# A change to a kernel

A Trainium2 kernel in raw Bass. Each change is traced through the code before it is run; then its result is given, and at the end why.

## The inputs

From the reference program:

~~~python
kernel_name = 'mk_vit_tower_d1_tok_img768_r4_3629e8'
~~~

The reference program's inputs, by name, type and shape:

~~~text
x: float32 [8, 3, 128, 128]
L0_tok_W: float32 [192, 768]
L0_tok_b: float32 [192]
L0_attn_Wq: float32 [192, 192]
L0_attn_bq: float32 [192]
L0_attn_Wk: float32 [192, 192]
L0_attn_bk: float32 [192]
L0_attn_Wv: float32 [192, 192]
L0_attn_bv: float32 [192]
L0_attn_Wo: float32 [192, 192]
L0_attn_bo: float32 [192]
L0_ffn_gate_w: float32 [32, 192]
L0_ffn_W1: float32 [32, 192, 512]
L0_ffn_b1: float32 [32, 512]
L0_ffn_W2: float32 [32, 512, 512]
L0_ffn_b2: float32 [32, 512]
L0_ffn_W3: float32 [32, 512, 64]
L0_ffn_b3: float32 [32, 64]
L0_ffn_Wl: float32 [32, 64, 192]
L0_ffn_bl: float32 [32, 192]
~~~

## The kernel

This version passes the check below. Parts that the changes do not touch are left out, as marked.

~~~python
from contextlib import ExitStack
import concourse.bass as bass
from concourse import mybir
F32 = mybir.dt.float32
BF16 = mybir.dt.bfloat16
I32 = mybir.dt.int32
U32 = mybir.dt.uint32
ALU = mybir.AluOpType
ACT = mybir.ActivationFunctionType
AX = mybir.AxisListType
P = 128
TOKENS, D = 512, 192
TILES = TOKENS // P
SEQ = 64
FEAT = 768
KT = FEAT // P
HEADS, HD = 12, 16
D0, D1 = 128, 64
H0, H1 = D0 // HD, D1 // HD
HP = HEADS // 2
VC = 2 * (HD + 1)
E, HID, BOT = 32, 512, 64
HT = HID // P
UNITS = E // 2
CAP = 64
EXTRA = 2 * TOKENS // CAP
NOWHERE = float(1 << 20)
RING = 4
W1C, W2C, W3C = 3 * HID, 2 * HT * HID, 2 * HT * BOT
LO, HI = W1C, W2C + W3C + D
WC = LO + HI
EPS = 1e-5
LAG = 3.0
(AT_LN1, AT_XNT, AT_QKV, AT_BIAS, AT_ROPE, AT_QKT, AT_SCORES, AT_SOFT, AT_PT, AT_VALUES, AT_ATT,
 AT_PROJECT, AT_LN2, AT_X2T, AT_GATE, AT_CHOOSE, AT_RANK, AT_SLOT) = (
    2.5, 5, 6, 8.5, 9.5, 12, 15, 16.5, 19, 21, 23, 26, 28, 30, 32, 33, 35, 36)
C_ID, C_TRI, C_CAUS, C_COS, C_SIN, C_M0, C_M1, C_IOTA, C_PAIR = range(9)
C_COLS = [P, P, SEQ, 2 * HD, 2 * HD, H0, H1, E, UNITS]
C_AT = [sum(C_COLS[:i]) for i in range(len(C_COLS) + 1)]
NC_ = C_AT[-1]
def vit_layer(nc, xp_d, wt_d, wqk_d, wv_d, wo_d, gate_d, rows_d, bv_d, consts_d, experts_d,
              b12_d, b3_d, bl_d, out_d):
    slots_d = nc.dram_tensor("slots_d", ((UNITS + EXTRA) * P, D), F32, kind="Internal").ap()
    results_d = nc.dram_tensor("results_d", ((UNITS + EXTRA) * P, D), F32, kind="Internal").ap()
    ctx = ExitStack()
    with ctx:
        def sb(name, shape, dt=F32):
            return ctx.enter_context(nc.sbuf_tensor(name, shape, dt))
        def sem(name):
            return ctx.enter_context(nc.semaphore(name))
        ring = sb("ring", [P, RING, WC])
        cst = sb("cst", [P, NC_])
        def const(i):
            return cst[:, C_AT[i]:C_AT[i + 1]]
        ident = const(C_ID)
        xp = sb("xp", [P, TILES, KT * P])
        wt = sb("wt", [P, KT, D])
# ... lines 58 to 64 left out
        b3 = sb("b3", [P, UNITS])
        bl = sb("bl", [E, D])
        identb = sb("identb", [P, P], BF16)
        causb = sb("causb", [P, H0, SEQ], BF16)
        trib = sb("trib", [P, P], BF16)
        onesb = sb("onesb", [P, P], BF16)
        halfneg = sb("halfneg", [P, 1])
        h = sb("h", [P, TILES, D])
        stats = sb("stats", [P, TILES, 6])
        mv = sb("mv", [P, TILES, 2])
        rstd = sb("rstd", [P, TILES])
        xn = sb("xn", [P, 2, D])
        xnT = sb("xnT", [P, 2, 2, P])
        qkb = sb("qkb", [P, 2, 2 * D])
        rcos = sb("rcos", [P, 2, 2 * D])
        rsin = sb("rsin", [P, 2 * D])
        rot = sb("rot", [P, 2, 2 * D])
        qT = sb("qT", [P, 2, 2, P])
        kx0 = sb("kx0", [P, 2, 2, H0 * SEQ])
        kx1 = sb("kx1", [P, 2, 2, H1 * SEQ])
        vbd = sb("vbd", [P, TILES, 2, HP * VC])
        smax = sb("smax", [P, 2, HEADS])
        ssub = sb("ssub", [P, HEADS * SEQ])
        prob = sb("prob", [P, 2, HEADS * SEQ])
        pT = sb("pT", [P, 2, HP * P])
        rden = sb("rden", [P, 2, HEADS])
        att = sb("att", [P, 2, D])
        attT = sb("attT", [P, 2, 2, P])
        h2 = sb("h2", [P, TILES, D])
        xn2 = sb("xn2", [P, TILES, D])
        xn2T = sb("xn2T", [P, 2, 2, P])
        lg = sb("lg", [P, TILES, E])
        s4 = sb("s4", [P, 8, TILES])
        top = sb("top", [P, TILES, 8])
        topi = sb("topi", [P, TILES, 8], U32)
        topf = sb("topf", [P, TILES, 2])
        oh = sb("oh", [P, TILES, 2, E])
        ohb = sb("ohb", [P, TILES, E], BF16)
        rtmp = kx0[:].rearrange("p a i n -> p (a i n)")
        ohr = rtmp[:, 0:TILES * 2 * E].rearrange("p (t k e) -> p t k e", t=TILES, k=2)
        gs, ge, prb, wd = (rtmp[:, i * P:(i + 1) * P].rearrange("p (t e) -> p t e", e=E) for i in range(2, 6))
        rank2 = sb("rank2", [P, TILES, 2])
        slot2 = sb("slot2", [P, 5, TILES, 2])
# ... lines 108 to 110 left out
        sl = sb("sl", [P, TILES, 2], I32)
        w12 = sb("w12", [P, 2, TILES])
        cnti = sb("cnti", [P, E], I32)
        xtra = sb("xtra", [P, 6, UNITS])
        bext = sb("bext", [P, E])
        xcount = sb("xcount", [1, EXTRA])
        xlist = sb("xlist", [1, EXTRA + 1], I32)
        y0 = prob[:, 0, :].rearrange("p (t d) -> p t d", t=TILES)
        wdT = prob[0:E, 1, 0:TILES * P].rearrange("p (t n) -> p t n", t=TILES)
        xtab = prob[0:1, 1, TILES * P:TILES * P + EXTRA * UNITS].rearrange("p (j u) -> p j u", j=EXTRA)
        blank = sb("blank", [P, D])
        xs = kx1[:].rearrange("p a i n -> p (a i n)")[:, 0:RING * D].rearrange("p (s c) -> p s c", s=RING)
        after_wt = wt[:].rearrange("p k d -> p (k d)")
        xm = after_wt[:, 0:2 * P].rearrange("p (b s) -> p b s", b=2)
        ob = after_wt[:, 2 * P:2 * P + RING * D].rearrange("p (b d) -> p b d", b=RING)
        picked = rtmp[:, 0:2 * TILES * D].rearrange("p (t k d) -> p t k d", t=TILES, k=2)
        xt = sb("xt", [P, 2, P])
        pre1, pre2, hb1, hb2, h1T_, h2T_ = (
            xp[:].rearrange("p t k -> p (t k)")[:, i * HID:(i + 1) * HID] for i in range(6))
        h1T, h2T = (v.rearrange("p (k s) -> p k s", k=HT) for v in (h1T_, h2T_))
        zbd = sb("zbd", [P, P])
        held = sb("held", [1, 1])
        bank = [ctx.enter_context(nc.psum_tensor(f"bank{i}", [P, 512], F32)) for i in range(8)]
        s_xp = [sem(f"s_xp{t}") for t in range(TILES)]
        s_wt, s_cst, s_rows, s_wqkv, s_late = map(sem, ("s_wt", "s_cst", "s_rows", "s_wqkv", "s_late"))
        s_lo = [sem(f"s_lo{i}") for i in range(RING)]
        s_hi = [sem(f"s_hi{i}") for i in range(RING)]
        s_set = sem("s_set")
        s_cast = sem("s_cast")
        s_v = sem("s_v")
        s_blank, s_scat, s_spill, s_out = map(sem, ("s_blank", "s_scat", "s_spill", "s_out"))
        s_xs = [sem(f"s_xs{i}") for i in range(RING)]
        (embedded, h_done, st1, rs1, xn_done, xnt_ps, xnt_done, qk_ps, v_ps, qkb_done, cos_done, v_done,
         rot_done, qt_ps, kt_ps, qt_done, kx1_done, kx0_done, sc_ps, sub_done, exp_done, pt_ps, pt_done,
         pv_ps, att_done, at_ps, at_done, wo_ps, hbo_done, st2, rs2, xn2_done, x2_ps, x2_done,
         lg_ps, lg_done, out_done) = (sem(n) for n in (
             "embedded h_done st1 rs1 xn_done xnt_ps xnt_done qk_ps v_ps qkb_done cos_done v_done "
             "rot_done qt_ps kt_ps qt_done kx1_done kx0_done sc_ps sub_done exp_done pt_ps pt_done "
             "pv_ps att_done at_ps at_done wo_ps hbo_done st2 rs2 xn2_done x2_ps x2_done "
             "lg_ps lg_done out_done").split())
        gsub, gexp, oh_done, rank_ps, rank_read, first_done, slot_done, xlist_done, wd_done, wdt_ps, wdt_done, bl_ps, y0_done = (
            sem(n) for n in ("gsub gexp oh_done rank_ps rank_read first_done slot_done xlist_done wd_done wdt_ps wdt_done "
                             "bl_ps y0_done").split())
        (x_ps, x_done, l1_ps, c1_done, ta_ps, a1_done, g1_done, l2_ps, c2_done, tb_ps, a2_done, g2_done,
# ... lines 155 to 161 left out
        def in_order(stages):
            return [(fn, t) for _, t, fn in sorted(((t * LAG + at, t, fn) for fn, at in stages for t in range(TILES)),
                                                   key=lambda x: x[:2])]
        @block.sync
        def _(sp):
            def load_lo(pair, s):
                sp.dma_start(ring[:, s, 0:LO], experts_d[pair, :, 0:LO]).then_inc(s_lo[s], 16)
            def load_hi(pair, s):
                sp.dma_start(ring[:, s, LO:WC], experts_d[pair, :, LO:WC]).then_inc(s_hi[s], 16)
            def load_rows(unit_, s):
                sp.dma_start(xs[:, s, :], by_unit[:, bass.ds(unit_, 1), :].rearrange("p u c -> p (u c)"))\
                    .then_inc(s_xs[s], 16)
# ... lines 174 to 191 left out
            for u in range(RING):
                load_lo(u, u)
                load_hi(u, u)
                if u == 1:
                    sp.wait_ge(s_set, 10)
                    zeros = blank[:].unsqueeze(1).to_broadcast([P, UNITS, D])
                    sp.dma_start(by_unit[:, 0:UNITS, :], zeros).then_inc(s_blank, 16)
# ... lines 199 to 204 left out
            def store(unit_, s):
                sp.dma_start(results_d.rearrange("(u p) c -> p u c", p=P)[:, bass.ds(unit_, 1), :]
                             .rearrange("p u c -> p (u c)"), ob[:, s, :]).then_inc(s_ob[s], 16)
# ... lines 208 to 226 left out
            for s in range(1, RING):
                sp.wait_ge(o_done, UNITS - RING + 1 + s)
                store(UNITS - RING + s, s)
            with sp.If(extra > 1):
                with sp.Fori(1, extra) as j:
                    pair = sp.value_load(xlist[0:1, bass.ds(j, 1)], min_val=0, max_val=UNITS - 1)
                    sp.wait_ge(o_done, j + UNITS)
# ... lines 234 to 236 left out
                    load_hi(pair, 0)
            with sp.If(extra > 0):
                sp.wait_ge(o_done, extra + UNITS)
                store(extra + (UNITS - 1), 0)
            for t in range(TILES):
                sp.wait_ge(out_done, t + 1)
                sp.dma_start(out_d.rearrange("(t p) d -> p t d", p=P)[:, t, :], y0[:, t, :]).then_inc(s_out, 16)
            sp.wait_ge(s_out, 16 * TILES)
        @block.gpsimd
        def _(pool):
            finished = []
            def done(ins, signal):
                ins.then_inc(signal, 1)
                finished.append(signal)
                pool.wait_ge(signal, finished.count(signal))
            done(pool.memset(vbd[:], 0.0), s_set)
            vr = vbd[:].rearrange("p t i (c v) -> p (t i c) v", v=VC)
            done(pool.memset(vr[0:64, :, HD:HD + 1], 1.0), s_set)
            done(pool.memset(vr[64:P, :, VC - 1:VC], 1.0), s_set)
            done(pool.memset(halfneg[:], -0.5), s_set)
            done(pool.memset(qT[D1:P, :, 1, :], 0.0), s_set)
            done(pool.memset(kx1[D1:P], 0.0), s_set)
            done(pool.memset(blank[:], 0.0), s_set)
            done(pool.memset(onesb[:], 1.0), s_set)
            done(pool.memset(xt[:], 0.0), s_set)
            done(pool.memset(zbd[:], 0.0), s_set)
            for s in range(RING):
                done(pool.memset(held[:], 0.0), s_ob[s])
            def inverse_root(t, stat, ready):
                pool.wait_ge(stat, t + 1)
                done(pool.tensor_scalar(rstd[:, t:t + 1], mv[:, t, 1:2], EPS, None, ALU.add), s_pool)
                done(pool.tensor_tensor(rstd[:, t:t + 1], rstd[:, t:t + 1], halfneg[:], ALU.pow), ready)
            def ln1(t):
                inverse_root(t, st1, rs1)
            def rope_cos(t):
                pool.wait_ge(qkb_done, t + 1)
                if t >= 2:
                    pool.wait_ge(rot_done, t - 1)
                done(pool.tensor_tensor(rcos[:, t % 2, :].rearrange("p (a n d) -> p a n d", a=2, d=HD),
                                   qkb[:, t % 2, :].rearrange("p (a n d) -> p a n d", a=2, d=HD),
                                   const(C_COS).rearrange("p (a d) -> p a d", a=2).unsqueeze(2)
                                   .to_broadcast([P, 2, HEADS, HD]), ALU.mult), cos_done)
            def hbo_add(t):
                pool.wait_ge(xn_done, t + 1)
                done(pool.tensor_tensor(h[:, t, :], h[:, t, :], rows[:, 3 * D:4 * D], ALU.add), hbo_done)
            def ln2(t):
                inverse_root(t, st2, rs2)
            def dispatch(t):
                pool.wait_ge(first_done, t + 1)
                pool.wait_ge(xn2_done, t + 1)
                if t == 0:
                    pool.wait_ge(s_blank, 48)
                for k in range(2):
                    pool.indirect_dma_start(slots_d, bass.IndirectOffsetOnAxis(ap=first_sl[:, t, k:k + 1], axis=0),
                                            xn2[:, t, :], None, bounds_check=UNITS * P - 1, oob_is_err=False)\
                        .then_inc(s_scat, 16)
            pool.wait_ge(s_rows, 16)
# ... lines 294 to 297 left out
            pool.wait_ge(xlist_done, 1)
            extra = pool.value_load(xlist[0:1, EXTRA:EXTRA + 1], min_val=0, max_val=EXTRA)
            with pool.If(extra > 0):
                for t in range(TILES):
                    for k in range(2):
                        pool.indirect_dma_start(slots_d, bass.IndirectOffsetOnAxis(ap=spill_sl[:, t, k:k + 1], axis=0),
                                                xn2[:, t, :], None, bounds_check=(UNITS + EXTRA) * P - 1,
                                                oob_is_err=False).then_inc(s_spill, 16)
            for s in range(1, RING):
                pool.wait_ge(s_ob[s], 1 + 16 * (UNITS // RING))
            pool.wait_ge(s_ob[0], extra * 16 + (1 + 16 * (UNITS // RING)))
            pool.tensor_tensor(held[:], halfneg[0:1, :], halfneg[0:1, :], ALU.add).then_inc(s_pool, 1)
            pool.wait_ge(y0_done, 1)
            for t in range(TILES):
                for k in range(2):
                    pool.indirect_dma_start(picked[:, t, k, :], None, results_d,
                                            bass.IndirectOffsetOnAxis(ap=sl[:, t, k:k + 1], axis=0))\
                        .then_inc(s_pick[t], 16)
        @block.scalar
        def _(act):
            act.wait_ge(s_cst, 16)
            act.activation(identb[:], ident, ACT.Copy)
            act.activation(trib[:], const(C_TRI), ACT.Copy)
            act.activation(causb[:], const(C_CAUS).unsqueeze(1).to_broadcast([P, H0, SEQ]),
                           ACT.Copy).then_inc(s_cast, 1)
            act.wait_ge(s_set, 10)
            def copies(dst, src_bank, t, ready, done):
                act.wait_ge(ready, t + 1)
                act.activation(dst[:, t % 2, 0, :], src_bank[:, 0:P], ACT.Copy)
                act.activation(dst[0:D1, t % 2, 1, :], src_bank[0:D1, P:2 * P], ACT.Copy).then_inc(done, 1)
            def xn_t(t):
                if t >= 2:
                    act.wait_ge(v_ps, t - 1)
                copies(xnT, bank[2], t, xnt_ps, xnt_done)
            def q_t(t):
                if t >= 2:
                    act.wait_ge(sc_ps, t - 1)
                copies(qT, bank[6], t, qt_ps, qt_done)
                for n in range(H1):
                    last = act.activation(
                        kx1[0:D1, t % 2].rearrange("p i (n s) -> p i n s", s=SEQ)[:, :, n, :],
                        bank[6][0:D1, 2 * P:3 * P].rearrange("p (i s) -> p i s", s=SEQ),
                        ACT.Copy, scale=const(C_M1)[0:D1, n:n + 1])
                last.then_inc(kx1_done, 1)
            def exp_s(t):
                if t >= 2:
                    act.wait_ge(pt_ps, t - 1)
                act.wait_ge(sub_done, t + 1)
                act.activation(prob[:, t % 2, :], ssub[:], ACT.Exp).then_inc(exp_done, 1)
            def p_t(t):
                if t >= 2:
                    act.wait_ge(pv_ps, t - 1)
                act.wait_ge(pt_ps, t + 1)
                act.activation(pT[:, t % 2, 0:4 * P], bank[2][:], ACT.Copy)
                act.activation(pT[:, t % 2, 4 * P:6 * P], bank[3][:, 0:2 * P], ACT.Copy).then_inc(pt_done, 1)
            def att_t(t):
                if t >= 2:
                    act.wait_ge(wo_ps, t - 1)
                copies(attT, bank[6], t, at_ps, at_done)
            def xn2_t(t):
                if t >= 2:
                    act.wait_ge(lg_ps, t - 1)
                copies(xn2T, bank[2], t, x2_ps, x2_done)
            for stage, t in in_order([(xn_t, AT_XNT), (q_t, AT_QKT), (exp_s, AT_SOFT), (p_t, AT_PT),
                                      (att_t, AT_ATT), (xn2_t, AT_X2T)]):
                stage(t)
            act.wait_ge(gsub, 1)
            act.activation(ge, gs, ACT.Exp).then_inc(gexp, 1)
            def copy_1(u):
                act.wait_ge(l1_ps, u + 1)
                act.activation(pre1[:], bank[1][:], ACT.Copy).then_inc(c1_done, 1)
            def copy_2(u):
                act.wait_ge(l2_ps, u + 1)
                act.activation(pre2[:], bank[2][:], ACT.Copy).then_inc(c2_done, 1)
            def gelu_1(u):
                act.wait_ge(a1_done, u + 1)
                act.activation(h1T_, hb1[:], ACT.Gelu).then_inc(g1_done, 1)
            def gelu_2(u):
                act.wait_ge(a2_done, u + 1)
                act.activation(h2T_, hb2[:], ACT.Gelu).then_inc(g2_done, 1)
            def unit(u, more):
                copy_2(u)
                if more:
                    copy_1(u + 1)
                gelu_2(u)
                if more:
                    gelu_1(u + 1)
            copy_1(0)
            gelu_1(0)
            with act.Fori(0, UNITS - 1) as u:
                unit(u, True)
            unit(UNITS - 1, False)
            act.wait_ge(xlist_done, 1)
            extra = act.value_load(xlist[0:1, EXTRA:EXTRA + 1], min_val=0, max_val=EXTRA)
            with act.If(extra > 0):
                with act.Fori(0, extra) as j:
                    copy_1(j + UNITS)
                    gelu_1(j + UNITS)
                    copy_2(j + UNITS)
                    gelu_2(j + UNITS)
        @block.vector
        def _(dve):
            chain = [0]
            def link(ins):
                chain[0] += 1
                ins.then_inc(s_v, 1)
                dve.wait_ge(s_v, chain[0])
            def ln1_a(t):
                dve.wait_ge(embedded, t + 1)
                ins = dve.tensor_tensor(h[:, t, :], bank[t % 2][:, 0:D], rows[:, 0:D], ALU.add)
                ins.then_inc(h_done, 1)
                dve.wait_ge(h_done, t + 1)
                link(dve.bn_stats(stats[:, t, :], h[:, t, :]))
                dve.bn_aggr(mv[:, t, :], stats[:, t, :]).then_inc(st1, 1)
            def ln1_b(t):
                dve.wait_ge(rs1, t + 1)
                if t >= 2:
                    dve.wait_ge(xnt_ps, t - 1)
                dve.wait_ge(st1, t + 1)
                dve.tensor_scalar(xn[:, t % 2, :], h[:, t, :], mv[:, t, 0:1], rstd[:, t:t + 1],
                                  ALU.subtract, ALU.mult).then_inc(xn_done, 1)
            def qkv(t):
                dve.wait_ge(qk_ps, t + 1)
# ... lines 421 to 434 left out
            def rope(t):
# ... lines 436 to 447 left out
                if t >= 2:
                    dve.wait_ge(kt_ps, t - 1)
                dve.tensor_tensor(rot[:, t % 2, :], rcos[:, t % 2, :], rsin[:], ALU.add).then_inc(rot_done, 1)
            def keys(t):
                dve.wait_ge(kt_ps, t + 1)
                if t >= 2:
                    dve.wait_ge(sc_ps, t - 1)
                for i in range(2):
                    last = dve.tensor_tensor(
                        kx0[:, t % 2, i, :].rearrange("p (n s) -> p n s", s=SEQ),
                        bank[7][:, i * SEQ:(i + 1) * SEQ].unsqueeze(1).to_broadcast([P, H0, SEQ]),
                        const(C_M0).unsqueeze(2).to_broadcast([P, H0, SEQ]), ALU.mult)
                last.then_inc(kx0_done, 1)
            def scores(t):
# ... lines 462 to 471 left out
                dve.tensor_tensor(out[:, H0:HEADS, :], s1, m[:, H0:HEADS].unsqueeze(2).to_broadcast([P, H1, SEQ]),
                                  ALU.subtract).then_inc(sub_done, 1)
            def attend(t):
                dve.wait_ge(pv_ps, t + 1)
                pv = bank[4][:, 0:HP * VC].rearrange("p (n v) -> p n v", v=HD + 1)
                if t >= 2:
                    dve.wait_ge(at_ps, t - 1)
                link(dve.reciprocal(rden[:, t % 2, :], pv[:, :, HD]))
                dve.tensor_tensor(att[:, t % 2, :].rearrange("p (n d) -> p n d", d=HD), pv[:, :, 0:HD],
                                  rden[:, t % 2, :].unsqueeze(2).to_broadcast([P, HEADS, HD]), ALU.mult)\
                    .then_inc(att_done, 1)
            def ln2_a(t):
                dve.wait_ge(wo_ps, t + 1)
                dve.wait_ge(hbo_done, t + 1)
                link(dve.tensor_tensor(h2[:, t, :], bank[0][:, 0:D], h[:, t, :], ALU.add))
                link(dve.bn_stats(stats[:, t, :], h2[:, t, :]))
                dve.bn_aggr(mv[:, t, :], stats[:, t, :]).then_inc(st2, 1)
            def ln2_b(t):
                dve.wait_ge(rs2, t + 1)
                dve.wait_ge(st2, t + 1)
                dve.tensor_scalar(xn2[:, t, :], h2[:, t, :], mv[:, t, 0:1], rstd[:, t:t + 1],
                                  ALU.subtract, ALU.mult).then_inc(xn2_done, 1)
            iota = const(C_IOTA)
            def choose(t):
                dve.wait_ge(lg_ps, t + 1)
                dve.tensor_copy(lg[:, t, :], bank[5][:, 0:E]).then_inc(lg_done, 1)
                dve.wait_ge(lg_done, t + 1)
                link(dve.max(top[:, t, :], lg[:, t, :]))
                link(dve.max_index(topi[:, t, :], top[:, t, :], lg[:, t, :]))
                link(dve.tensor_copy(topf[:, t, :], topi[:, t, 0:2]))
                link(dve.tensor_tensor(oh[:, t], iota.unsqueeze(1).to_broadcast([P, 2, E]),
                                       topf[:, t, :].unsqueeze(2).to_broadcast([P, 2, E]), ALU.is_equal))
                dve.tensor_tensor(ohb[:, t, :], oh[:, t, 0, :], oh[:, t, 1, :], ALU.add).then_inc(oh_done, 1)
            def place(t):
                dve.wait_ge(rank_ps, t + 1)
                if t == 0:
                    dve.wait_ge(sc_ps, TILES)
                dve.tensor_tensor(ohr[:, t], bank[7][:, 0:E].unsqueeze(1).to_broadcast([P, 2, E]),
                                  oh[:, t], ALU.mult).then_inc(rank_read, 1)
                dve.wait_ge(rank_read, t + 1)
                link(dve.tensor_reduce(rank2[:, t, :], ohr[:, t], AX.X, ALU.add))
                dve.tensor_scalar(slot2[:, 0, t, :], rank2[:, t, :], float(CAP), NOWHERE, ALU.is_ge, ALU.mult)
# ... lines 514 to 518 left out
            dve.wait_ge(s_cst, 16)
            dve.wait_ge(s_set, 10)
            dve.wait_ge(s_wqkv, 96)
            for stage, t in in_order([(ln1_a, AT_LN1), (ln1_b, AT_XNT - 0.5), (qkv, AT_BIAS), (rope, AT_ROPE),
# ... lines 523 to 538 left out
            incl_ = src
            link(dve.tensor_tensor(xtab, incl_[0:1, :].unsqueeze(1).to_broadcast([1, EXTRA, UNITS]),
                                   iota[0:1, 0:EXTRA].unsqueeze(2).to_broadcast([1, EXTRA, UNITS]), ALU.is_le))
            link(dve.tensor_reduce(xcount[:], xtab, AX.X, ALU.add))
            link(dve.tensor_scalar(xcount[:], xcount[:], float(UNITS - 1), None, ALU.min))
            dve.tensor_copy(xlist[:, 0:EXTRA], xcount[:])
            link(dve.tensor_copy(xlist[:, EXTRA:EXTRA + 1], incl_[0:1, UNITS - 1:UNITS]))
            base = xtra[:, 4, :]
            dve.memset(base[:, 0:1], 0.0)
            link(dve.tensor_copy(base[:, 1:UNITS], incl_[:, 0:UNITS - 1]))
            link(dve.tensor_tensor(base, base, const(C_PAIR), ALU.subtract))
            for e in range(2):
                last = dve.tensor_scalar(bext[:].rearrange("p (u e) -> p u e", e=2)[:, :, e], base,
                                         float(UNITS - 1), float(P), ALU.add, ALU.mult)
            link(last)
            beyond, plain, jump, round_, away = (slot2[:, i] for i in range(5))
            dve.tensor_copy(rounds[:], rank2[:])
            link(dve.tensor_tensor(ohr, bext[:].unsqueeze(1).unsqueeze(1).to_broadcast(both), oh[:], ALU.mult))
            dve.tensor_scalar(rounds[:], rounds[:], 6, 6, ALU.logical_shift_right, ALU.logical_shift_left)
            dve.tensor_scalar(beyond, rank2[:], float(CAP), None, ALU.is_ge)
            link(dve.tensor_reduce(jump, ohr, AX.X, ALU.add))
            link(dve.tensor_tensor(round_, rounds[:], jump, ALU.add))
            dve.tensor_scalar(away, beyond, -NOWHERE, NOWHERE, ALU.mult, ALU.add)
            link(dve.tensor_tensor(round_, round_, beyond, ALU.mult))
            link(dve.tensor_tensor(plain, plain, round_, ALU.add))
            dve.tensor_copy(sl[:], plain)
            dve.tensor_tensor(spill_sl[:], plain, away, ALU.add).then_inc(xlist_done, 1)
            m, z, rz, den = (s4[:, i, :] for i in range(4))
            m = top[:, :, 0]
            dve.tensor_tensor(gs, lg[:], m.unsqueeze(2).to_broadcast(wide), ALU.subtract).then_inc(gsub, 1)
            dve.wait_ge(gexp, 1)
            link(dve.tensor_reduce(z, ge, AX.X, ALU.add))
            link(dve.reciprocal(rz, z))
            link(dve.tensor_tensor(prb, ge, rz.unsqueeze(2).to_broadcast(wide), ALU.mult))
            link(dve.tensor_tensor(ohr, prb.unsqueeze(2).to_broadcast(both), oh[:], ALU.mult))
            for k in range(2):
                last = dve.tensor_reduce(w12[:, k, :], ohr[:, :, k, :], AX.X, ALU.add)
            link(last)
            link(dve.tensor_tensor(den, w12[:, 0, :], w12[:, 1, :], ALU.add))
            link(dve.tensor_scalar(den, den, 1e-20, None, ALU.add))
            link(dve.reciprocal(rz, den))
            link(dve.tensor_tensor(w12[:], w12[:], rz.unsqueeze(1).to_broadcast([P, 2, TILES]), ALU.mult))
            for k in range(2):
                last = dve.tensor_tensor(ohr[:, :, k, :], oh[:, :, k, :], w12[:, k, :].unsqueeze(2)
                                         .to_broadcast(wide), ALU.mult)
            link(last)
            dve.tensor_tensor(wd, ohr[:, :, 0, :], ohr[:, :, 1, :], ALU.add).then_inc(wd_done, 1)
            dve.wait_ge(wdt_ps, 1)
            dve.tensor_copy(prob[0:E, 1, 0:TILES * P], bank[6][0:E, :]).then_inc(wdt_done, 1)
            dve.wait_ge(bl_ps, 1)
            for t in range(TILES):
                last = dve.tensor_tensor(y0[:, t, :], bank[t // 2 + 2][:, (t % 2) * D:(t % 2 + 1) * D],
                                         h2[:, t, :], ALU.add)
            last.then_inc(y0_done, 1)
            def rows_in(u, b):
                dve.wait_ge(x_ps, u + 1)
                dve.tensor_copy(xm[:, b, :], bank[0][:, 64:64 + P])
                dve.tensor_copy(xt[0:64, b, 0:64], bank[0][0:64, 0:64])
                dve.tensor_copy(xt[64:P, b, 64:P], bank[0][64:P, P + 64:2 * P]).then_inc(x_done, 1)
            def add_bias(u, pair, k, out, bank_, ready, done):
                dve.wait_ge(ready, u + 1)
                dve.tensor_tensor(out[:].rearrange("p (k s) -> p k s", s=CAP),
                                  bank_[:].rearrange("p (k s) -> p k s", s=CAP),
                                  pair_bias(pair, k).to_broadcast([P, 2 * HT, CAP]), ALU.add).then_inc(done, 1)
            def pair_bias(pair, k):
                return b12[:, bass.ds(pair, 1), k, :].rearrange("p u k -> p (u k)").unsqueeze(2)
            def bottle(u, pair):
                dve.wait_ge(l3_ps, u + 1)
                for half in range(2):
                    q = slice(64 * half, 64 * half + 64)
                    last = dve.tensor_scalar(zbd[q, q], bank[5][q, 0:CAP], b3[q, bass.ds(pair, 1)], None, ALU.add)
                last.then_inc(z_done, 1)
            def results(u, s, sent):
                dve.wait_ge(o_ps, u + 1)
                dve.wait_ge(s_ob[s], sent)
                dve.tensor_copy(ob[:, s, :], bank[6][:, 0:D]).then_inc(o_done, 1)
            def unit(g, s, more, more2):
                u = g * RING + s
                add_bias(u, u, 1, hb2, bank[4], tb_ps, a2_done)
                if more:
                    add_bias(u + 1, u + 1, 0, hb1, bank[3], ta_ps, a1_done)
                bottle(u, u)
                if more2:
                    rows_in(u + 2, s % 2)
                results(u, s, g * 16 + 1)
            dve.wait_ge(s_late, 16 * 7)
            rows_in(0, 0)
            rows_in(1, 1)
            add_bias(0, 0, 0, hb1, bank[3], ta_ps, a1_done)
            with dve.Fori(0, UNITS // RING - 1) as g:
                for s in range(RING):
                    unit(g, s, True, True)
            for s in range(RING):
                unit(UNITS // RING - 1, s, s + 1 < RING, s + 2 < RING)
            dve.wait_ge(xlist_done, 1)
            extra = dve.value_load(xlist[0:1, EXTRA:EXTRA + 1], min_val=0, max_val=EXTRA)
            with dve.If(extra > 0):
                with dve.Fori(0, extra) as j:
                    pair = dve.value_load(xlist[0:1, bass.ds(j, 1)], min_val=0, max_val=UNITS - 1)
                    u = j + UNITS
                    rows_in(u, 0)
                    add_bias(u, pair, 0, hb1, bank[3], ta_ps, a1_done)
                    add_bias(u, pair, 1, hb2, bank[4], tb_ps, a2_done)
                    bottle(u, pair)
                    results(u, 0, j * 16 + (1 + 16 * (UNITS // RING)))
            for t in range(TILES):
                dve.wait_ge(s_pick[t], 16 * 2)
                for k in range(2):
                    last = dve.scalar_tensor_tensor(y0[:, t, :], picked[:, t, k, :], w12[:, k, t:t + 1], y0[:, t, :],
                                                    ALU.mult, ALU.add)
                    last.then_inc(out_done, 1) if k else link(last)
        @block.tensor
        def _(pe):
            mm, tr = nc.tensor.matmul, nc.tensor.transpose
            def channels_t(src, out_bank):
                tr(out_bank[:, 0:P], src[:, 0:D0], ident)
                return tr(out_bank[0:D1, P:2 * P], src[:, D0:D], ident)
            def embed(t):
                pe.wait_ge(s_xp[t], 16)
                if t >= 2:
                    pe.wait_ge(h_done, t - 1)
                for k in range(KT):
                    last = mm(bank[t % 2][:, 0:D], xp[:, t, k * P:(k + 1) * P], wt[:, k, :],
                              start=k == 0, stop=k == KT - 1)
                last.then_inc(embedded, 1)
            def xn_t(t):
                pe.wait_ge(xn_done, t + 1)
                if t >= 1:
                    pe.wait_ge(xnt_done, t)
                channels_t(xn[:, t % 2, :], bank[2]).then_inc(xnt_ps, 1)
# ... lines 669 to 683 left out
            def qk_t(t):
                pe.wait_ge(rot_done, t + 1)
                if t >= 1:
                    pe.wait_ge(kx1_done, t)
                    pe.wait_ge(kx0_done, t)
                r = rot[:, t % 2, :]
                channels_t(r[:, 0:D], bank[6])
                tr(bank[6][0:D1, 2 * P:3 * P], r[:, D + D0:2 * D], ident).then_inc(qt_ps, 1)
                tr(bank[7][:, 0:P], r[:, D:D + D0], ident).then_inc(kt_ps, 1)
            def scores(t):
                if t == 0:
# ... lines 695 to 713 left out
            def p_t(t):
                pe.wait_ge(xnt_done, TILES) if t == 0 else pe.wait_ge(pt_done, t)
                pe.wait_ge(exp_done, t + 1)
                for c in range(HP):
                    last = tr(bank[2 + c // 4][:, (c % 4) * P:(c % 4 + 1) * P],
                              prob[:, t % 2, c * P:(c + 1) * P], ident)
                last.then_inc(pt_ps, 1)
# ... lines 721 to 734 left out
            def att_t(t):
                pe.wait_ge(kx1_done, TILES) if t == 0 else pe.wait_ge(at_done, t)
                pe.wait_ge(att_done, t + 1)
                channels_t(att[:, t % 2, :], bank[6]).then_inc(at_ps, 1)
            def project(t):
                if t == 0:
                    pe.wait_ge(sub_done, TILES)
                    pe.wait_ge(s_late, 16 * 7)
                else:
                    pe.wait_ge(st2, t)
                pe.wait_ge(at_done, t + 1)
                mm(bank[0][:, 0:D], attT[:, t % 2, 0, :], wo0[:], start=True, stop=False)
                mm(bank[0][:, 0:D], attT[0:D1, t % 2, 1, :], wo1[:], start=False, stop=True).then_inc(wo_ps, 1)
            def xn2_t(t):
                pe.wait_ge(pt_done, TILES) if t == 0 else pe.wait_ge(x2_done, t)
                pe.wait_ge(xn2_done, t + 1)
                channels_t(xn2[:, t, :], bank[2]).then_inc(x2_ps, 1)
            def gate(t):
                pe.wait_ge(v_done, TILES) if t == 0 else pe.wait_ge(lg_done, t)
                pe.wait_ge(x2_done, t + 1)
                o = bank[5][:, 0:E]
                mm(o, xn2T[:, t % 2, 0, :], g0[:], start=True, stop=False)
                mm(o, xn2T[0:D1, t % 2, 1, :], g1[:], start=False, stop=True).then_inc(lg_ps, 1)
            def rank(t):
                pe.wait_ge(kx0_done, TILES) if t == 0 else pe.wait_ge(rank_read, t)
                pe.wait_ge(oh_done, t + 1)
                o = bank[7][:, 0:E]
                for t2 in range(t + 1):
                    last = mm(o, trib[:] if t2 == t else onesb[:], ohb[:, t2, :], start=t2 == 0, stop=t2 == t)
                last.then_inc(rank_ps, 1)
            pe.wait_ge(s_wt, 16)
            pe.wait_ge(s_cst, 16)
            pe.wait_ge(s_wqkv, 96)
            for stage, t in in_order([(embed, 0), (xn_t, AT_XNT), (qkv, AT_QKV), (qk_t, AT_QKT), (scores, AT_SCORES),
                                      (p_t, AT_PT), (values, AT_VALUES), (att_t, AT_ATT), (project, AT_PROJECT),
                                      (xn2_t, AT_X2T), (gate, AT_GATE), (rank, AT_RANK)]):
                stage(t)
            pe.wait_ge(att_done, TILES)
            for t in range(TILES):
                last = mm(bank[4][:, 0:E], onesb[:], ohb[:, t, :], start=t == 0,
                          stop=t == TILES - 1)
            last.then_inc(rank_ps, 1)
            pe.wait_ge(wd_done, 1)
            pe.wait_ge(at_done, TILES)
            for t in range(TILES):
                last = tr(bank[6][0:E, t * P:(t + 1) * P], wd[:, t, :], ident)
            last.then_inc(wdt_ps, 1)
            pe.wait_ge(wdt_done, 1)
            for t in range(TILES):
                last = mm(bank[t // 2 + 2][:, (t % 2) * D:(t % 2 + 1) * D], wdT[:, t, :], bl[:],
                          start=True, stop=True)
            last.then_inc(bl_ps, 1)
            def rows_t(u, s, arrived):
                pe.wait_ge(s_xs[s], arrived)
                pe.wait_ge(x_done, u)
                tr(bank[0][:, 0:P], xs[:, s, 0:D0], ident)
                tr(bank[0][:, P:2 * P], xs[:, s, D1:D], ident).then_inc(x_ps, 1)
            def w1(s, c):
                return ring[:, s, c * HID:(c + 1) * HID]
            def layer_1(u, s, b, arrived):
                pe.wait_ge(x_done, u + 1)
                pe.wait_ge(s_lo[s], arrived)
                mm(bank[1][0:64, :], xm[:, b, 64:P], w1(s, 0), start=True, stop=False, skip_group_check=True)
                mm(bank[1][64:P, :], xm[:, b, 0:64], w1(s, 1), start=True, stop=False, skip_group_check=True)
                mm(bank[1][:], xt[:, b, :], w1(s, 2), start=False, stop=True, skip_group_check=True)\
                    .then_inc(l1_ps, 1)
            def hidden_t(u, pre, out_bank, ready, done):
                pe.wait_ge(ready, u + 1)
                for k in range(HT):
                    last = tr(out_bank[:, k * P:(k + 1) * P], pre[:, k * P:(k + 1) * P], ident)
                last.then_inc(done, 1)
            def layer_2(u, s, arrived):
                pe.wait_ge(s_hi[s], arrived)
                pe.wait_ge(g1_done, u + 1)
                for k in range(HT):
                    for half in range(2):
                        q = slice(64 * half, 64 * half + 64)
                        c = LO + (half * HT + k) * HID
                        last = mm(bank[2][q, :], h1T[:, k, q], ring[:, s, c:c + HID], start=k == 0,
                                  stop=k == HT - 1)
                last.then_inc(l2_ps, 1)
            def layer_3(u, s):
                pe.wait_ge(g2_done, u + 1)
                for half in range(2):
                    q = slice(64 * half, 64 * half + 64)
                    for k in range(HT):
                        c = LO + W2C + (half * HT + k) * BOT
                        last = mm(bank[5][q, 0:CAP], ring[:, s, c:c + BOT], h2T[:, k, q], start=k == 0,
                                  stop=k == HT - 1)
                last.then_inc(l3_ps, 1)
            def layer_4(u, s):
                pe.wait_ge(z_done, u + 1)
                mm(bank[6][:, 0:D], zbd[:], ring[:, s, WC - D:WC], start=True, stop=True).then_inc(o_ps, 1)
            def unit(g, s, more, more2):
                u = g * RING + s
                def arrival(ahead):
                    return (g + (s + ahead) // RING) * 16 + 16
                layer_2(u, s, arrival(0))
                if more:
                    nxt = (s + 1) % RING
                    layer_1(u + 1, nxt, nxt % 2, arrival(1))
                hidden_t(u, pre2, bank[4], c2_done, tb_ps)
                if more:
                    hidden_t(u + 1, pre1, bank[3], c1_done, ta_ps)
                layer_3(u, s)
                if more2:
                    rows_t(u + 2, (s + 2) % RING, arrival(2))
                layer_4(u, s)
            pe.wait_ge(y0_done, 1)
            rows_t(0, 0, 16)
            rows_t(1, 1, 16)
            layer_1(0, 0, 0, 16)
            hidden_t(0, pre1, bank[3], c1_done, ta_ps)
            with pe.Fori(0, UNITS // RING - 1) as g:
                for s in range(RING):
                    unit(g, s, True, True)
            for s in range(RING):
                unit(UNITS // RING - 1, s, s + 1 < RING, s + 2 < RING)
            pe.wait_ge(xlist_done, 1)
            extra = pe.value_load(xlist[0:1, EXTRA:EXTRA + 1], min_val=0, max_val=EXTRA)
            with pe.If(extra > 0):
                with pe.Fori(0, extra) as j:
                    u = j + UNITS
                    arrived = j * 16 + (UNITS // RING + 1) * 16
                    rows_t(u, 0, arrived)
                    layer_1(u, 0, 0, arrived)
                    hidden_t(u, pre1, bank[3], c1_done, ta_ps)
                    layer_2(u, 0, arrived)
                    hidden_t(u, pre2, bank[4], c2_done, tb_ps)
                    layer_3(u, 0)
                    layer_4(u, 0)
def kernel(**inputs):
    import numpy as np
    import concourse.bacc as bacc
    from concourse.bass_utils import run_bass_kernel_spmd
    a = {k: np.asarray(v) for k, v in inputs.items()}
    x = a["x"].reshape(TILES, 2, 3, 8, 16, 8, 16).transpose(0, 4, 6, 2, 1, 3, 5)
    x = x.reshape(TILES, KT, P, P).transpose(0, 2, 1, 3).reshape(TILES, P, KT * P)
    wt = a["L0_tok_W"].T.reshape(KT, P, D).transpose(1, 0, 2)
    wqk = np.concatenate([a["L0_attn_Wq"].T, a["L0_attn_Wk"].T], 1)
    wv = a["L0_attn_Wv"].T.reshape(D, HP, 2, HD).transpose(0, 2, 1, 3).reshape(D, D)
    bv = a["L0_attn_bv"].reshape(HP, 2, HD).transpose(1, 0, 2).reshape(2, HP * HD)
    rows = np.concatenate([a["L0_tok_b"], a["L0_attn_bq"], a["L0_attn_bk"], a["L0_attn_bo"]])
    w1 = a["L0_ffn_W1"].reshape(UNITS, 2, D, HID)
    tails = np.concatenate([w1[:, 0, 0:D1], w1[:, 1, D0:D]], 1)
    w2 = a["L0_ffn_W2"].reshape(UNITS, 2, HT, P, HID).transpose(0, 3, 1, 2, 4).reshape(UNITS, P, W2C)
    w3 = a["L0_ffn_W3"].reshape(UNITS, 2, HT, P, BOT).transpose(0, 3, 1, 2, 4).reshape(UNITS, P, W3C)
    wl = a["L0_ffn_Wl"].reshape(UNITS, 2 * BOT, D)
    experts = np.concatenate([w1[:, 0, D1:D], w1[:, 1, 0:D0], tails, w2, w3, wl], 2)
    def by_hidden(b):
        return b.reshape(UNITS, 2, HT, P).transpose(3, 0, 2, 1).reshape(P, UNITS, HT * 2)
    b12 = np.stack([by_hidden(a["L0_ffn_b1"]), by_hidden(a["L0_ffn_b2"])], 2)
    b3 = a["L0_ffn_b3"].reshape(UNITS, 2 * BOT).T
    c = np.zeros((P, NC_), np.float32)
    def put(i, v):
        c[:, C_AT[i]:C_AT[i + 1]] = v
    p = np.arange(P)
    put(C_ID, p[:, None] == p[None, :])
    put(C_TRI, p[:, None] < p[None, :])
    put(C_CAUS, np.where(np.arange(SEQ)[None, :] > (p % SEQ)[:, None], -1e30, 0.0))
    inv = (1.0 / 10000.0 ** (np.arange(0, HD, 2, dtype=np.float32) / np.float32(HD))).astype(np.float32)
    ang = (p % SEQ).astype(np.float32)[:, None] * inv[None, :]
    cos, sin = np.cos(ang), np.sin(ang)
    scale = 1.0 / np.sqrt(np.float32(HD))
    cos2, sin2 = np.concatenate([cos, cos], 1), np.concatenate([-sin, sin], 1)
    put(C_COS, np.concatenate([cos2 * scale, cos2], 1))
    put(C_SIN, np.concatenate([sin2 * scale, sin2], 1))
    put(C_M0, (p // HD)[:, None] == np.arange(H0)[None, :])
    put(C_M1, (p // HD)[:, None] == np.arange(H1)[None, :])
    put(C_IOTA, np.arange(E)[None, :])
    put(C_PAIR, np.arange(UNITS)[None, :])
    arrays = {"xp": x, "wt": wt, "wqk": wqk, "wv": wv, "wo": a["L0_attn_Wo"].T, "gate": a["L0_ffn_gate_w"].T,
              "rows": rows, "bv": bv, "consts": c, "experts": experts, "b12": b12, "b3": b3,
              "bl": a["L0_ffn_bl"]}
    arrays = {f"in_{k}": np.ascontiguousarray(v) for k, v in arrays.items()}
    nc = bacc.Bacc("TRN2", target_bir_lowering=False, num_devices=1)
    args = [nc.dram_tensor(k, v.shape, F32, kind="ExternalInput").ap() for k, v in arrays.items()]
    out = nc.dram_tensor("out", (TOKENS, D), F32, kind="ExternalOutput").ap()
    vit_layer(nc, *args, out)
    r = run_bass_kernel_spmd(nc, [arrays], core_ids=[0])
    return r.results[0]["out"].reshape(TILES * 2, SEQ, D)
~~~

## The check

Each version is built for the chip and then run in the instruction-level simulator with its race detector on. The run must end, and the outputs must be finite and agree with the reference within bounds. A version can fail by a data race, a semaphore race, a deadlock, NaN or inf, wrong values, a read of memory that it has not written, or a refusal by the build. The simulator fills memory that was never written with NaN and refuses most reads of bytes that still belong to an earlier tile.

## Change 1, to the kernel above

~~~diff
--- before.py
+++ after.py
@@ -30,6 +30,7 @@
 LO, HI = W1C, W2C + W3C + D
 WC = LO + HI
 EPS = 1e-5
+WARM_1, WARM_2 = 22, 12
 LAG = 3.0
 (AT_LN1, AT_XNT, AT_QKV, AT_BIAS, AT_ROPE, AT_QKT, AT_SCORES, AT_SOFT, AT_PT, AT_VALUES, AT_ATT,
  AT_PROJECT, AT_LN2, AT_X2T, AT_GATE, AT_CHOOSE, AT_RANK, AT_SLOT) = (
@@ -75,8 +76,8 @@
         rstd = sb("rstd", [P, TILES])
         xn = sb("xn", [P, 2, D])
         xnT = sb("xnT", [P, 2, 2, P])
-        qkb = sb("qkb", [P, 2, 2 * D])
-        rcos = sb("rcos", [P, 2, 2 * D])
+        qk_area = sb("qk_area", [P, 4, 2 * D])
+        qkb, rcos = qk_area[:, 0:2], qk_area[:, 2:4]
         rsin = sb("rsin", [P, 2 * D])
         rot = sb("rot", [P, 2, 2 * D])
         qT = sb("qT", [P, 2, 2, P])
@@ -123,7 +124,7 @@
         after_wt = wt[:].rearrange("p k d -> p (k d)")
         xm = after_wt[:, 0:2 * P].rearrange("p (b s) -> p b s", b=2)
         ob = after_wt[:, 2 * P:2 * P + RING * D].rearrange("p (b d) -> p b d", b=RING)
-        picked = rtmp[:, 0:2 * TILES * D].rearrange("p (t k d) -> p t k d", t=TILES, k=2)
+        picked = qk_area[:].rearrange("p t (k d) -> p t k d", k=2)
         xt = sb("xt", [P, 2, P])
         pre1, pre2, hb1, hb2, h1T_, h2T_ = (
             xp[:].rearrange("p t k -> p (t k)")[:, i * HID:(i + 1) * HID] for i in range(6))
@@ -249,6 +250,7 @@
                 ins.then_inc(signal, 1)
                 finished.append(signal)
                 pool.wait_ge(signal, finished.count(signal))
+            done(pool.memset(blank[:], 0.0), s_set)
             done(pool.memset(vbd[:], 0.0), s_set)
             vr = vbd[:].rearrange("p t i (c v) -> p (t i c) v", v=VC)
             done(pool.memset(vr[0:64, :, HD:HD + 1], 1.0), s_set)
@@ -256,7 +258,6 @@
             done(pool.memset(halfneg[:], -0.5), s_set)
             done(pool.memset(qT[D1:P, :, 1, :], 0.0), s_set)
             done(pool.memset(kx1[D1:P], 0.0), s_set)
-            done(pool.memset(blank[:], 0.0), s_set)
             done(pool.memset(onesb[:], 1.0), s_set)
             done(pool.memset(xt[:], 0.0), s_set)
             done(pool.memset(zbd[:], 0.0), s_set)
@@ -307,7 +308,6 @@
                 pool.wait_ge(s_ob[s], 1 + 16 * (UNITS // RING))
             pool.wait_ge(s_ob[0], extra * 16 + (1 + 16 * (UNITS // RING)))
             pool.tensor_tensor(held[:], halfneg[0:1, :], halfneg[0:1, :], ALU.add).then_inc(s_pool, 1)
-            pool.wait_ge(y0_done, 1)
             for t in range(TILES):
                 for k in range(2):
                     pool.indirect_dma_start(picked[:, t, k, :], None, results_d,
@@ -361,8 +361,6 @@
             for stage, t in in_order([(xn_t, AT_XNT), (q_t, AT_QKT), (exp_s, AT_SOFT), (p_t, AT_PT),
                                       (att_t, AT_ATT), (xn2_t, AT_X2T)]):
                 stage(t)
-            act.wait_ge(gsub, 1)
-            act.activation(ge, gs, ACT.Exp).then_inc(gexp, 1)
             def copy_1(u):
                 act.wait_ge(l1_ps, u + 1)
                 act.activation(pre1[:], bank[1][:], ACT.Copy).then_inc(c1_done, 1)
@@ -384,6 +382,8 @@
                     gelu_1(u + 1)
             copy_1(0)
             gelu_1(0)
+            act.wait_ge(gsub, 1)
+            act.activation(ge, gs, ACT.Exp).then_inc(gexp, 1)
             with act.Fori(0, UNITS - 1) as u:
                 unit(u, True)
             unit(UNITS - 1, False)
@@ -563,33 +563,6 @@
             link(dve.tensor_tensor(plain, plain, round_, ALU.add))
             dve.tensor_copy(sl[:], plain)
             dve.tensor_tensor(spill_sl[:], plain, away, ALU.add).then_inc(xlist_done, 1)
-            m, z, rz, den = (s4[:, i, :] for i in range(4))
-            m = top[:, :, 0]
-            dve.tensor_tensor(gs, lg[:], m.unsqueeze(2).to_broadcast(wide), ALU.subtract).then_inc(gsub, 1)
-            dve.wait_ge(gexp, 1)
-            link(dve.tensor_reduce(z, ge, AX.X, ALU.add))
-            link(dve.reciprocal(rz, z))
-            link(dve.tensor_tensor(prb, ge, rz.unsqueeze(2).to_broadcast(wide), ALU.mult))
-            link(dve.tensor_tensor(ohr, prb.unsqueeze(2).to_broadcast(both), oh[:], ALU.mult))
-            for k in range(2):
-                last = dve.tensor_reduce(w12[:, k, :], ohr[:, :, k, :], AX.X, ALU.add)
-            link(last)
-            link(dve.tensor_tensor(den, w12[:, 0, :], w12[:, 1, :], ALU.add))
-            link(dve.tensor_scalar(den, den, 1e-20, None, ALU.add))
-            link(dve.reciprocal(rz, den))
-            link(dve.tensor_tensor(w12[:], w12[:], rz.unsqueeze(1).to_broadcast([P, 2, TILES]), ALU.mult))
-            for k in range(2):
-                last = dve.tensor_tensor(ohr[:, :, k, :], oh[:, :, k, :], w12[:, k, :].unsqueeze(2)
-                                         .to_broadcast(wide), ALU.mult)
-            link(last)
-            dve.tensor_tensor(wd, ohr[:, :, 0, :], ohr[:, :, 1, :], ALU.add).then_inc(wd_done, 1)
-            dve.wait_ge(wdt_ps, 1)
-            dve.tensor_copy(prob[0:E, 1, 0:TILES * P], bank[6][0:E, :]).then_inc(wdt_done, 1)
-            dve.wait_ge(bl_ps, 1)
-            for t in range(TILES):
-                last = dve.tensor_tensor(y0[:, t, :], bank[t // 2 + 2][:, (t % 2) * D:(t % 2 + 1) * D],
-                                         h2[:, t, :], ALU.add)
-            last.then_inc(y0_done, 1)
             def rows_in(u, b):
                 dve.wait_ge(x_ps, u + 1)
                 dve.tensor_copy(xm[:, b, :], bank[0][:, 64:64 + P])
@@ -625,6 +598,26 @@
             rows_in(0, 0)
             rows_in(1, 1)
             add_bias(0, 0, 0, hb1, bank[3], ta_ps, a1_done)
+            m, z, rz, den = (s4[:, i, :] for i in range(4))
+            m = top[:, :, 0]
+            dve.tensor_tensor(gs, lg[:], m.unsqueeze(2).to_broadcast(wide), ALU.subtract).then_inc(gsub, 1)
+            dve.wait_ge(gexp, 1)
+            link(dve.tensor_reduce(z, ge, AX.X, ALU.add))
+            link(dve.reciprocal(rz, z))
+            link(dve.tensor_tensor(prb, ge, rz.unsqueeze(2).to_broadcast(wide), ALU.mult))
+            link(dve.tensor_tensor(ohr, prb.unsqueeze(2).to_broadcast(both), oh[:], ALU.mult))
+            for k in range(2):
+                last = dve.tensor_reduce(w12[:, k, :], ohr[:, :, k, :], AX.X, ALU.add)
+            link(last)
+            link(dve.tensor_tensor(den, w12[:, 0, :], w12[:, 1, :], ALU.add))
+            link(dve.tensor_scalar(den, den, 1e-20, None, ALU.add))
+            link(dve.reciprocal(rz, den))
+            link(dve.tensor_tensor(w12[:], w12[:], rz.unsqueeze(1).to_broadcast([P, 2, TILES]), ALU.mult))
+            for k in range(2):
+                last = dve.tensor_tensor(ohr[:, :, k, :], oh[:, :, k, :], w12[:, k, :].unsqueeze(2)
+                                         .to_broadcast(wide), ALU.mult)
+            link(last)
+            dve.tensor_tensor(wd, ohr[:, :, 0, :], ohr[:, :, 1, :], ALU.add).then_inc(wd_done, 1)
             with dve.Fori(0, UNITS // RING - 1) as g:
                 for s in range(RING):
                     unit(g, s, True, True)
@@ -641,6 +634,12 @@
                     add_bias(u, pair, 1, hb2, bank[4], tb_ps, a2_done)
                     bottle(u, pair)
                     results(u, 0, j * 16 + (1 + 16 * (UNITS // RING)))
+            dve.wait_ge(wdt_ps, 1)
+            dve.tensor_copy(prob[0:E, 1, 0:TILES * P], bank[7][0:E, :]).then_inc(wdt_done, 1)
+            for t in range(TILES):
+                dve.wait_ge(bl_ps, t + 1)
+                dve.tensor_tensor(y0[:, t, :], bank[t][:, 0:D], h2[:, t, :], ALU.add).then_inc(y0_done, 1)
+            dve.wait_ge(y0_done, TILES)
             for t in range(TILES):
                 dve.wait_ge(s_pick[t], 16 * 2)
                 for k in range(2):
@@ -762,6 +761,11 @@
                 for t2 in range(t + 1):
                     last = mm(o, trib[:] if t2 == t else onesb[:], ohb[:, t2, :], start=t2 == 0, stop=t2 == t)
                 last.then_inc(rank_ps, 1)
+            def keep_warm(products):
+                for _ in range(products):
+                    mm(bank[7][:, 0:D], blank[:, 0:P], blank[:], start=True, stop=True)
+            pe.wait_ge(s_set, 1)
+            keep_warm(WARM_1)
             pe.wait_ge(s_wt, 16)
             pe.wait_ge(s_cst, 16)
             pe.wait_ge(s_wqkv, 96)
@@ -774,16 +778,6 @@
                 last = mm(bank[4][:, 0:E], onesb[:], ohb[:, t, :], start=t == 0,
                           stop=t == TILES - 1)
             last.then_inc(rank_ps, 1)
-            pe.wait_ge(wd_done, 1)
-            pe.wait_ge(at_done, TILES)
-            for t in range(TILES):
-                last = tr(bank[6][0:E, t * P:(t + 1) * P], wd[:, t, :], ident)
-            last.then_inc(wdt_ps, 1)
-            pe.wait_ge(wdt_done, 1)
-            for t in range(TILES):
-                last = mm(bank[t // 2 + 2][:, (t % 2) * D:(t % 2 + 1) * D], wdT[:, t, :], bl[:],
-                          start=True, stop=True)
-            last.then_inc(bl_ps, 1)
             def rows_t(u, s, arrived):
                 pe.wait_ge(s_xs[s], arrived)
                 pe.wait_ge(x_done, u)
@@ -840,7 +834,8 @@
                 if more2:
                     rows_t(u + 2, (s + 2) % RING, arrival(2))
                 layer_4(u, s)
-            pe.wait_ge(y0_done, 1)
+            pe.wait_ge(rank_read, TILES)
+            keep_warm(WARM_2)
             rows_t(0, 0, 16)
             rows_t(1, 1, 16)
             layer_1(0, 0, 0, 16)
@@ -863,6 +858,14 @@
                     hidden_t(u, pre2, bank[4], c2_done, tb_ps)
                     layer_3(u, 0)
                     layer_4(u, 0)
+            pe.wait_ge(wd_done, 1)
+            for t in range(TILES):
+                last = tr(bank[7][0:E, t * P:(t + 1) * P], wd[:, t, :], ident)
+            last.then_inc(wdt_ps, 1)
+            pe.wait_ge(wdt_done, 1)
+            pe.wait_ge(a1_done, extra + UNITS)
+            for t in range(TILES):
+                mm(bank[t][:, 0:D], wdT[:, t, :], bl[:], start=True, stop=True).then_inc(bl_ps, 1)
 def kernel(**inputs):
     import numpy as np
     import concourse.bacc as bacc
~~~

### Trace

1. The hunks in diff order.
 - Constants `WARM_1, WARM_2 = 22, 12`.
 - `qkb` and `rcos` become halves of `qk_area` [P, 4, 384].
 - `picked` moves from `rtmp` (kx0) to `qk_area`.
 - Pool: the `blank` memset moves first; `pool.wait_ge(y0_done, 1)` goes.
 - Scalar: the `gsub` wait and `Exp` move behind `copy_1(0)`, `gelu_1(0)`.
 - Vector: the softmax block moves behind `add_bias(0, ...)`. The `wdT` copy (bank 7 instead of 6) and the `y0` adds (banks 0 to 3, one `y0_done` per tile) move behind the extra units.
 - Tensor: `keep_warm` into bank 7 twice; the `wd` block moves to the end; `y0_done` becomes `rank_read`; new wait on `a1_done`.

2. Shapes. `qk_area` holds 4*384 = 1536 floats per partition, the sum of the two former tensors, so space does not grow. `picked` splits 384 into k=2, d=192, with t=4: 1536 floats exactly. `qkb[:, t % 2, :]` and `rcos[:, t % 2, :]` index the slices in the same way.

3. `s_set` count. The memsets are now blank, vbd, two vr, halfneg, qT, kx1, onesb, xt, zbd: ten, matching `wait_ge(s_set, 10)`. Each is followed by a Pool wait on its own count, so value 1 can only mean that `blank` is complete. `pe.wait_ge(s_set, 1)` therefore covers the SBUF read of `blank`. Only Pool increments `s_set`.

4. First warm-up. `mm(bank[7][:, 0:D], blank[:, 0:P], blank[:], start=True, stop=True)` has K=128, M=128, N=192, fp32 into one bank: legal. The next printed user of bank 7 is the PE transpose in `qk_t(0)`; the Trainium skill's TensorE page says matmuls start and complete in program order. DVE reads bank 7 only after `kt_ps`, incremented later. No reader meets the warm-up.

5. Second warm-up. Is any read of bank 7 still open? `keys` reads it, then `place(t)` reads it with `.then_inc(rank_read, 1)`. `pe.wait_ge(rank_read, TILES)` waits for the fourth read. The count matmuls use bank 4. Bank 7 is free. `blank` is only read after its memset, by the DMA as well.

6. What did the removed `pe.wait_ge(y0_done, 1)` cover for the banks?
 - Bank 0: `ln2_a(3)` reads it under `link`, whose `s_v` wait precedes `place(3)`, so `rank_read` = 4 covers it.
 - Bank 1: `project(0)` waited `sub_done` 4; the embeds' reads precede by `h_done`, which DVE waits on.
 - Bank 2: `gate(3)` waited `x2_done` 4. Bank 3: `xn2_t(0)` waited `pt_done` 4.
 - Bank 5: `lg_done` 4 is awaited on DVE before `place(3)`.
 - Bank 6: `project(3)` waited `at_done` 4, so the deleted `at_done` wait was a repeat.

7. Bank 4 is the sharper case: the expert counts sit there, read by DVE in left-out lines. First new write: `hidden_t(0, pre2, bank[4], ...)` waits `c2_done` 1. That needs `copy_2(0)`, which needs `l2_ps` 1, then `g1_done` 1, then `a1_done` 1. `add_bias(0, ...)` stands after the whole index computation on DVE, whose printed consumers are linked, such as `xtab` from `incl_`. The count read is a data ancestor of those. The exact counting line is left out, but the chain closes behind its consumers.

8. Start-up cycle check. PE: `rows_t(0)` gives `x_ps` 1; `rows_t(1)` waits `x_done` 1 from `rows_in(0, 0)`; then `x_ps` 2, `layer_1(0)` gives `l1_ps` 1. ACT `copy_1(0)` gives `c1_done` 1, PE gives `ta_ps` 1, DVE `add_bias` gives `a1_done` 1, ACT `gelu_1(0)`. Only then ACT waits `gsub`; DVE issues `gs` right after `add_bias` and waits `gexp`. PE meanwhile runs `layer_2(0)` and waits for `c2_done`, which ACT supplies after `Exp`. Nothing in `gs` needs PE. No cycle.

9. Softmax buffers. `ohr` is floats 0..255, `gs` 256..383, `ge` 384..511, `prb` 512..639, `wd` 640..767 of kx0. Kx0's PE reads ended by the `sc_ps` 4 wait in `place(0)`. The previous `ohr` reader, the `jump` reduce, is linked. Expert views live in kx1, wt and xp, so no unit loop touches these floats; `h1T`, `pre1` and the rest end at 3072 in xp. `wd` then survives until the end, since `picked` no longer covers it.

10. `link` counts. The moved block has all its links before `dve.Fori`; no helper inside the loops calls `link`. The final combine continues the Python count. `s_v` therefore keeps one increment per executed link.

11. Removed Pool wait. Can `picked` DMAs write too early? Pool has waited `xlist_done`, which follows every `rope` and `qkv` on DVE, with `rot_done` signalled by the last printed reader of `rcos`. Pool also waits on all `s_ob` totals: 1 + 64 = 65, plus `extra*16` for slot 0. That orders the results stores before the gather, and `o_done` in that chain comes from DVE well after `rope`. `sl` is written before `xlist_done`; its own copy has no link, but `s_ob` passes through later DVE work, and DVE is strict FIFO. DVE reads `picked` after `s_pick[t]` 32.

12. Tail on PE. `wd_done` 1 covers `wd`. Transposes [128, 32] to bank 7 [0:32, 128 columns each], four filling 512 columns. The previous bank 7 writer is the second warm-up, same queue. DVE waits `wdt_ps`, copies [0:32, 512] to `prob` plane 1, and signals `wdt_done`; the PE readers of `prob` finished before `pv_ps`, awaited in `attend`.

13. Tail banks 0 to 3. `wdt_done` already follows every DVE unit. Bank 0: `x_done` awaited by the last `layer_1`. Bank 1: `c1_done` awaited in the last `hidden_t`; bank 2: `c2_done` likewise. Bank 3: `a1_done`, incremented once per unit: 16 with extra = 0, 16 + extra otherwise, equal to `extra + UNITS`. A register expression as wait value outside the `If` already appears on Pool with `extra * 16`. K = 32 for `wdT[:, t, :]` and `bl`; `bl` is under `s_late` 112 awaited in `project(0)`.

14. Does bank 1 leave an accumulation group open? The new `start=True` clears the bits over all four quadrants and overwrites. The numbers are right. The new matmul lacks `skip_group_check`; no group remains open in the printed sequence.

15. Tail on DVE. Trips t = 0, 1, 3: wait `bl_ps` 1, 2, 4, read bank t, while PE writes only bank t+1 or later: no collision. `h2` has no alias. `wait_ge(y0_done, TILES)` = 4 orders `y0` before the combine. Printed waits on `y0_done` are otherwise gone. The SP's left-out lines are not seen. SP stores `y0` after `out_done` t+1, incremented at k = 1.

16. Weighing. No ordering fault follows from the printed lines. The riskiest new access is the PE write of bank 4 while the counts might still be read; `pe.wait_ge(g1_done, u + 1)` through `a1_done` closes it. The moved `picked` closes by `xlist_done` and the `s_ob` totals. Small doubt stays for the left-out lines and the group check on bank 1. The forecast is a pass.

Verdict before the run: it passes the check (chance of passing: 88 in 100).

### Result

The version passed the check.

## Why change 1 passed

A near version deadlocked:

~~~text
DeadlockException: Deadlock detected!
simulate(): machine quiescent with 29 timeline(s) still parked — deadlock:
  core 0 I-1022: parked on SemWait { wait: SyncWait { sync_type: semaphore, id: 182, ant_name: Some("ta_ps"), wait_mode: sem_ge_imm, wait_value: Some(1), wait_reg: None }, receive_overhead_ns: 7 }
  core 0 I-1761: parked on SemWait { wait: SyncWait { sync_type: semaphore, id: 181, ant_name: Some("c1_done"), wait_mode: sem_ge_imm, wait_value: Some(1), wait_reg: None }, receive_overhead_ns: 29 }
[cut]
~~~

From that version to this one:

~~~diff
--- before.py
+++ after.py
@@ -362,6 +362,4 @@
                                       (att_t, AT_ATT), (xn2_t, AT_X2T)]):
                 stage(t)
-            act.wait_ge(gsub, 1)
-            act.activation(ge, gs, ACT.Exp).then_inc(gexp, 1)
             def copy_1(u):
                 act.wait_ge(l1_ps, u + 1)
@@ -385,4 +383,6 @@
             copy_1(0)
             gelu_1(0)
+            act.wait_ge(gsub, 1)
+            act.activation(ge, gs, ACT.Exp).then_inc(gexp, 1)
             with act.Fori(0, UNITS - 1) as u:
                 unit(u, True)
~~~

The easiest break is the start-up ring of waits on three engines: Vector, Tensor and Scalar. In this version the Vector engine issues `gs`, the increment of `gsub`, only after `add_bias(0, 0, 0, hb1, bank[3], ta_ps, a1_done)`. That call needs `ta_ps` 1 from the tensor engine's `hidden_t(0, pre1, bank[3], c1_done, ta_ps)`. That in turn needs `c1_done` 1 from the Scalar engine's `copy_1(0)`.

Here `copy_1(0)` and `gelu_1(0)` stand before `act.wait_ge(gsub, 1)`, so each wait has a producer that does not depend on it.

The near version kept the `gsub` wait ahead of `copy_1(0)`. The ring then closes: Scalar waits for `gsub`, Vector for `ta_ps`, PE for `c1_done`. Two of its parked waits are printed, `ta_ps` at 1 (I-1022) and `c1_done` at 1 (I-1761); the Scalar wait on `gsub` falls in the cut part, and is the likely third. The rule comes from the code: each engine runs its own stream in order, so a wait must not stand ahead of the work that its producer needs.

The delayed `wd` also stays intact, because `picked` now lies in `qk_area` instead of over `rtmp`. How a chip behaves was not run.

The trace in hindsight. The forecast was right. Step 8 decided it: it follows `l1_ps`, `c1_done`, `ta_ps` and `a1_done`, and places the `gsub` wait after them, which is exactly the difference from the near version. Step 16 ranks bank 4 as the riskiest access, though the near run shows that the start-up order was a real danger too.



Step 7 rested partly on the left-out lines that read the expert counts in bank 4, and step 11 partly on the left-out readers of `qkb`. Step 14's doubt about the group check on bank 1 is settled by the pass, and so, for the simulator's schedule, are the doubts about the left-out lines.

To carry over. When a block with a cross-engine handshake moves later on one engine, walk the waits of every engine from the new place, and check that the partner engine's wait now stands after the work that the moved block itself needs.
